# Start-up ordering between the identity scratch and the bias load, and the shared seven-buffer SBUF pool across the phases of a float32r Strassen-Winograd LoRA linear

A Trainium2 kernel in raw Bass, reviewed for correctness before it was run.

## The reference

~~~python
import numpy as np
import jax
import jax.numpy as jnp
def _softmax(x, axis=-1):
    return jax.nn.softmax(x, axis=axis)
def _gelu(x):
    return jax.nn.gelu(x, approximate=True)
def _silu(x):
    return jax.nn.silu(x)
def _sigmoid(x):
    return jax.nn.sigmoid(x)
def _layernorm(x, axis=-1, eps=1e-05):
    m = jnp.mean(x, axis=axis, keepdims=True)
    v = jnp.var(x, axis=axis, keepdims=True)
    return (x - m) / jnp.sqrt(v + eps)
def _scatter_add(tgt, idx, src, axis=0):
    return tgt.at[idx].add(src)
def _segment_sum(src, seg, n):
    return jax.ops.segment_sum(src, seg, n)
kernel_name = 'mk_cond_resid_d1_seqx_r2_b7dd5e'
def setup_inputs(seed: int=0):
    np.random.seed(seed)
    _w = jnp.asarray
    def _rec_inputs():
        import jax
        import jax.numpy as jnp
        _rk = jax.random.key(seed)
        x = -0.000125 + 0.9999 * jax.random.normal(jax.random.fold_in(_rk, 1), (32, 128, 2048), jnp.float32)
        _lenS = 128 - jax.random.randint(jax.random.fold_in(_rk, 7), (32,), 0, max(1, 128 // 4) + 1, jnp.int32)
        _lenS2 = 128 - jax.random.randint(jax.random.fold_in(_rk, 8), (32,), 0, max(1, 128 // 4) + 1, jnp.int32)
        itok_B_6_15 = jax.random.randint(jax.random.fold_in(_rk, 11), (32,), 6, 16, jnp.int32)
        return (x, itok_B_6_15)
    x, itok_B_6_15 = _rec_inputs()
    def _L0_cond_setup():
        import jax, jax.numpy as jnp
        import numpy as np
        B, S, D_IN, D_OUT = (4, 1024, 2048, 2048)
        RANK, MAX_LORAS = (16, 32)
        key = jax.random.key(seed)
        ks = jax.random.split(key, 6)
        x = jax.random.normal(ks[0], (B, S, D_IN), dtype=jnp.float32)
        adapter_ids = jax.random.randint(ks[1], (B,), 0, MAX_LORAS)
        base_weight = jax.random.normal(ks[2], (D_OUT, D_IN), dtype=jnp.float32) * D_IN ** (-0.5)
        base_bias = jax.random.normal(ks[3], (D_OUT,), dtype=jnp.float32) * 0.01
        lora_A_w = jax.random.normal(ks[4], (MAX_LORAS, RANK, D_IN), dtype=jnp.float32) * D_IN ** (-0.5)
        lora_B_w = jax.random.normal(ks[5], (MAX_LORAS, D_OUT, RANK), dtype=jnp.float32) * RANK ** (-0.5)
        return {'x': x, 'adapter_ids': adapter_ids, 'base_weight': base_weight, 'base_bias': base_bias, 'lora_A_w': lora_A_w, 'lora_B_w': lora_B_w}
    _L0_cond_all = _L0_cond_setup()
    _L0_cond_in = {k: v for k, v in _L0_cond_all.items() if k in ('base_weight', 'base_bias', 'lora_A_w', 'lora_B_w')}
    del _L0_cond_all
    return {'x': x, 'itok_B_6_15': itok_B_6_15, 'L0_cond_base_weight': _L0_cond_in['base_weight'], 'L0_cond_base_bias': _L0_cond_in['base_bias'], 'L0_cond_lora_A_w': _L0_cond_in['lora_A_w'], 'L0_cond_lora_B_w': _L0_cond_in['lora_B_w']}
def reference(x, itok_B_6_15, L0_cond_base_weight, L0_cond_base_bias, L0_cond_lora_A_w, L0_cond_lora_B_w):
    import jax
    import jax.numpy as jnp
    def _L0_cond_ref(x, adapter_ids, base_weight, base_bias, lora_A_w, lora_B_w):
        import jax, jax.numpy as jnp
        import numpy as np
        B, S, D_IN, D_OUT = (4, 1024, 2048, 2048)
        RANK, MAX_LORAS = (16, 32)
        result = jnp.einsum('bsd,od->bso', x, base_weight) + base_bias
        A = lora_A_w[adapter_ids]
        Bw = lora_B_w[adapter_ids]
        h = jnp.einsum('bsd,brd->bsr', x, A)
        lora_out = jnp.einsum('bsr,bor->bso', h, Bw)
        result = result + lora_out
        return result.astype(x.dtype)
    x = x + _L0_cond_ref(x, itok_B_6_15, L0_cond_base_weight, L0_cond_base_bias, L0_cond_lora_A_w, L0_cond_lora_B_w)
    return x
_drawn_inputs = setup_inputs
def setup_inputs(seed=0):
    import zlib
    import numpy as np
    out = dict(_drawn_inputs(seed))
    spreads = {}
    factors = {'L0_cond_base_bias': 8.0}
    for name, (base, spread) in spreads.items():
        noise = np.random.default_rng([zlib.crc32(name.encode()), seed]).standard_normal(out[name].shape)
        drawn = base * np.exp(spread * noise) if base else spread * noise
        out[name] = jnp.asarray(drawn.astype(out[name].dtype))
    for name, factor in factors.items():
        out[name] = (out[name] * factor).astype(out[name].dtype)
    return out
~~~

## The kernel before

This version failed with a data race:

~~~text
RaceCondition: Single-core race (core 0)
WRITE(pool_54) without proper synchronization with prior op READ(pool_54) which is Pool instruction #8, but this WRITE is only synchronized with Pool instructions through #4. The current op is SDMA packets on HWDGE queue of SP (qSPDynamicHW) engines 0,1,2,3,4,5,6,7,8,9,10,11,12,13,14,15 (#29 on engine 0).
Prior Instruction I-5856 :  PL TensorCopy wait:S[eye_filled]>=2 out=[dt.float32r@eye_63_set:[[128, 128], [1, 128]]] in=[dt.float32@pool_54_set+6144:[[7168, 128], [1, 128]]]  update:S[eye_filled]++1
Current Instruction I-169 :  SP DMACopy out=[dt.float32@pool_54_set+6144:[[7168, 16], [1, 128]]] in=[dt.float32@bias_set:[[128, 16], [1, 128]]] queue=qSPDynamicHW mode=Copy oob_is_err=True cce_op=AluOpType.bypass single_packet=False ant_dge_precooked=True  update:S[pool_in6]+=16
~~~

~~~python
from collections import namedtuple
from contextlib import ExitStack
import numpy as np
import concourse.bass as bass
from concourse import mybir
from concourse.alu_op_type import AluOpType as ALU
P = 128
SEQS = 32
ROWS = 128
D_IN = 2048
D_OUT = 2048
RANK = 16
ADAPTERS = 32
CHUNKS = D_IN // P
KC = CHUNKS // 2
HALF = D_OUT // 2
BANK = 512
TILES = SEQS // 2
PAIRS = TILES // 2
PEELED = PAIRS - 2
SLOTS = 12
AHEAD = SLOTS - KC
AC = 2 * RANK
A_AT = (0, AC + HALF)
WIDE = AC + HALF + AC
BANKS_A = 3
COLS_A = (HALF + AC) // BANKS_A
H_BANK = (0, BANKS_A - 1)
H_AT = (0, COLS_A - AC)
DMA = 16
P1, P2, P6, P5, P4, P7, P3 = PHASES = range(7)
H_PHASES = (P1, P2, P5, P4)
LORA_PHASES = (P2, P4, P7, P3)
H_ENDS = (P2, P4)
SUM_PHASES = (P6, P7, P3)
ADD_PHASES = (P2, P5, P4)
S1, S2 = 0, 1
MAIN = {P1: (0, 0), P2: (0, 1), P6: (1, 0), P5: S1, P4: (1, 1), P7: (0, 0), P3: (0, 1)}
MORE = {P6: ((1, 1), (0, 0)), P7: ((1, 0),), P3: (S2,)}
MORE_AT = {P6: ((2, 4), (3, 5)), P7: ((3,), (5,)), P3: ((3,), (5,))}
OUT_AT = {P2: ((6,), (2,)), P5: ((2, 3), (4, 5)), P4: ((2,), (4,)), P7: ((2,), (4,)), P3: ((2,), (4,))}
B_AT = 6
PREP_AT = (2, 3, 4, 5)
BUFFERS = 7
PIECES = (None,) + tuple((half, q) for half in range(2) for q in range(4))
PIECE_IN = {P1: range(5), P6: range(5, 9)}
COLS_B = 3 * RANK + 2
TURN_AFTER, LORA_AFTER = 1, 2
Tile = namedtuple("Tile", "ph i j")
def after(tile, d):
    at = tile.j + d
    i, j = tile.i + at // 2, at % 2
    if isinstance(i, int) and not 0 <= i < PAIRS:
        return Tile(tile.ph + i // PAIRS, i % PAIRS, j)
    return Tile(tile.ph, i, j)
def row(tile):
    return 2 * tile.i + tile.j
def place(tile):
    return TILES * tile.ph + row(tile)
def nth(tile, phases):
    return TILES * phases.index(tile.ph) + row(tile)
def is_first(tile):
    return isinstance(tile.i, int) and tile.i == 0 and tile.j == 0
def is_last(tile):
    return isinstance(tile.i, int) and tile.i == PAIRS - 1 and tile.j == 1
def sums_by(tile):
    before = TILES * sum(len(MORE[ph]) for ph in SUM_PHASES if ph < tile.ph)
    return before + len(MORE.get(tile.ph, ())) * (row(tile) if tile.ph in SUM_PHASES else 0)
def loads_before(ph):
    n = [0] * BUFFERS
    for q in range(ph):
        n[0] += PAIRS
        n[1] += PAIRS
        if q == P1:
            for b in PREP_AT:
                n[b] += PAIRS
        n[B_AT] += len(PIECE_IN.get(q, ()))
        for at in (MORE_AT.get(q), OUT_AT.get(q)):
            if at:
                for j in range(2):
                    for b in at[j]:
                        n[b] += PAIRS
    return n
def stores_before(ph):
    n = [0] * BUFFERS
    for q in range(ph):
        if q == P1:
            for b in PREP_AT:
                n[b] += PAIRS
        if q == P6:
            for b in (0, 1, 2, 3):
                n[b] += PAIRS
        if q in (P2, P5, P7, P3):
            for j in range(2):
                for b in OUT_AT[q][j]:
                    n[b] += PAIRS
    return n
LOADS = [loads_before(ph) for ph in range(len(PHASES) + 1)]
STORES = [stores_before(ph) for ph in range(len(PHASES) + 1)]
def pieces(ph, j):
    if ph not in H_PHASES:
        return [(o, 0, BANK, o * BANK) for o in range(2)]
    found, out = [], 0
    for o in range(BANKS_A):
        low = AC if (j == 0 and o == 0) else 0
        n = COLS_A - AC if o == H_BANK[j] else COLS_A
        found.append((o, low, n, out))
        out += n
    return found
def slot(ph, k):
    return (KC * ph + k) % SLOTS
def slot_runs(ph):
    first = slot(ph, 0)
    n = min(KC, SLOTS - first)
    return [(first, 0, n)] + ([(0, n, KC - n)] if n < KC else [])
def piece_at(tile):
    n = tile.i - 1
    return PIECE_IN[tile.ph][n] if tile.ph in PIECE_IN and 0 <= n < len(PIECE_IN[tile.ph]) else None
def lora_kernel(nc, xT, x, wT, bias, aT, bT, ids, w_sums, s_sums, u4, bias_rows, b_stacks, out):
    f32, f32r = mybir.dt.float32, mybir.dt.float32r
    COPY = mybir.ActivationFunctionType.Copy
    ctx = ExitStack()
    with ctx:
        slab_at = (nc.sbuf_base + 31) // 32 * 32
        SLAB = (nc.sbuf_usable_end - slab_at) // 32 * 32
        ctx.enter_context(nc.sbuf_tensor("slab", [P, SLAB], mybir.dt.uint8))
        spot = [slab_at]
        def at(name, shape, dt, offset=None):
            o = spot[0] if offset is None else offset
            if offset is None:
                spot[0] += 4 * int(np.prod(shape[1:]))
                assert spot[0] <= slab_at + SLAB, spot[0] - slab_at - SLAB
            return nc.alloc_sbuf_tensor_at(name, shape, dt, offset=o)
        w_hi = at("w_hi", [P, SLOTS, WIDE], f32r)
        w_raw_at = spot[0]
        w_lo = at("w_lo", [P, SLOTS, HALF], f32r)
        w_raw = at("w_raw", [P, SLOTS, HALF], f32, offset=w_raw_at)
        x_hi = at("x_hi", [P, 2, KC, ROWS], f32r)
        x_lo = at("x_lo", [P, 2, KC, ROWS], f32r)
        pool = at("pool", [P, BUFFERS, HALF], f32)
        keep = at("keep", [P, TILES * HALF], f32)
        b_stack = at("b_stack", [P, 2, HALF], f32r)
        a_raw = at("a_raw", [P, 2, CHUNKS, RANK], f32)
        h_part = at("h_part", [P, TILES * AC], f32)
        h_keep = at("h_keep", [P, SEQS * RANK], f32)
        h_sum = at("h_sum", [P, AC], f32)
        h_cols = at("h_cols", [P, AC + AC], f32r)
        h_stack = at("h_stack", [P, ROWS], f32r)
        eye = at("eye", [P, P], f32r)
        ids_sb = at("ids_sb", [1, SEQS], mybir.dt.int32)
        eye_raw = pool[:, B_AT, 0:P]
        acc = [ctx.enter_context(nc.psum_tensor(f"acc{j}", [P, BANKS_A, BANK], f32)) for j in range(2)]
        turned = ctx.enter_context(nc.psum_tensor("turned", [P, BANK], f32))
        def sem(name):
            return ctx.enter_context(nc.semaphore(name))
        ids_in = sem("ids_in")
        first_in = [[sem(f"first_in{j}_{g}") for g in range(4)] for j in range(2)]
        pool_in = [sem(f"pool_in{b}") for b in range(BUFFERS)]
        pool_out = [sem(f"pool_out{b}") for b in range(BUFFERS)]
        keep_out = sem("keep_out")
        w_in = [sem(f"w_in{s}") for s in range(SLOTS)]
        a_in = [sem(f"a_in{j}") for j in range(2)]
        b_in = [sem(f"b_in{j}") for j in range(2)]
        eye_filled = sem("eye_filled")
        ready = sem("ready")
        first_hi = sem("first_hi")
        first_lo = sem("first_lo")
        x_summed = sem("x_summed")
        x_hi_done = sem("x_hi_done")
        x_lo_done = sem("x_lo_done")
        w_hi_done = sem("w_hi_done")
        w_lo_done = sem("w_lo_done")
        w_summed = sem("w_summed")
        a_taken = sem("a_taken")
        a_hi_done = sem("a_hi_done")
        a_ready = sem("a_ready")
        piece_hi_done = sem("piece_hi_done")
        piece_split = sem("piece_split")
        piece_out = sem("piece_out")
        bias_spread = sem("bias_spread")
        out_added = sem("out_added")
        h_paired = sem("h_paired")
        h_summed = sem("h_summed")
        h_hi_done = sem("h_hi_done")
        h_cols_ready = sem("h_cols_ready")
        h_turned = sem("h_turned")
        h_ready = sem("h_ready")
        chunk_used = sem("chunk_used")
        summed = sem("summed")
        lora_done = sem("lora_done")
        acc_read = sem("acc_read")
        p7_kept = sem("p7_kept")
        block = ctx.enter_context(nc.Block())
        def x_raw(j):
            return pool[:, j].rearrange("p (k r) -> p k r", k=KC)
        def x_count(tile):
            return place(tile) - 1
        def used_up(ph, k):
            return (TILES * ph + TILES - 1) * (KC - AHEAD) + k + 1
        def seq_of(tile, rows):
            return rows * TILES + row(tile)
        def h_at(tile):
            return (seq_of(tile, 1 if tile.ph in (P4, P7) else 0)) * RANK
        def whole_of(tile):
            if tile.ph in LORA_PHASES:
                return lora_done, nth(tile, LORA_PHASES) + 1
            return summed, place(tile) + 1
        def piece_of(n, what):
            return what[0:2 * KC, 0:P] if n == 0 else what
        @block.sync
        def _(sp):
            def adapter_of(seq):
                return sp.value_load(ids_sb[0:1, bass.ds(seq, 1)], min_val=0, max_val=ADAPTERS - 1)
            def block_of(tile, which):
                if which in (S1, S2):
                    return s_sums[which, bass.ds(row(tile), 1)].rearrange("o p (k r) -> o p k r", k=KC)
                rows, half = which
                return xT[bass.ds(seq_of(tile, rows), 1), :, half * KC:(half + 1) * KC]
            def load_x(tile):
                ph, i, j = tile
                if place(tile) < 4:
                    sp.wait_ge(first_lo, 7 + j)
                else:
                    sp.wait_ge(x_lo_done, x_count(tile) - 2)
                if ph in (P6, P5) and STORES[ph][j] + (i if ph == P6 else 0):
                    sp.wait_ge(pool_out[j], DMA * (STORES[ph][j] + (i if ph == P6 else 0)))
                if ph == P5:
                    b = MORE_AT[P6][j][0]
                    sp.wait_ge(pool_out[b], DMA * (STORES[P6][b] + i + 1))
                sp.dma_start(x_raw(j), block_of(tile, MAIN[ph])).then_inc(pool_in[j], DMA)
                if ph not in SUM_PHASES:
                    return
                for n, (which, b) in enumerate(zip(MORE[ph], MORE_AT[ph][j])):
                    stored = STORES[ph][b] + (i if ph == P6 and n == 0 else 0)
                    if stored:
                        sp.wait_ge(pool_out[b], DMA * stored)
                    if sums_by(tile) - len(MORE[ph]) > 0:
                        sp.wait_ge(x_summed, sums_by(tile) - len(MORE[ph]))
                    sp.dma_start(pool[:, b].rearrange("p (k r) -> p k r", k=KC),
                                 block_of(tile, which)).then_inc(pool_in[b], DMA)
            def store_sums(tile):
                _, i, j = tile
                for n, b in enumerate((MORE_AT[P6][j][0], j)):
                    sp.wait_ge(x_summed, sums_by(tile) + n + 1)
                    sp.dma_start(s_sums[n, bass.ds(row(tile), 1)], pool[:, b]).then_inc(pool_out[b], DMA)
            def load_a(tile):
                n = nth(tile, H_PHASES)
                adapter = adapter_of(seq_of(tile, 0 if tile.ph in (P1, P2) else 1))
                if not (isinstance(n, int) and n < 2):
                    sp.wait_ge(a_ready, n - 1)
                if tile.ph == P4:
                    sp.dma_start(a_raw[:, tile.j], aT[bass.ds(adapter, 1)]).then_inc(a_in[tile.j], DMA)
                else:
                    half = 1 if tile.ph == P2 else 0
                    sp.dma_start(a_raw[:, tile.j, 0:KC],
                                 aT[bass.ds(adapter, 1), :, half * KC:(half + 1) * KC]).then_inc(a_in[tile.j], DMA)
            def load_b(tile):
                ph, i, j = tile
                n = nth(tile, LORA_PHASES)
                adapter = adapter_of(seq_of(tile, 0 if ph in (P2, P3) else 1))
                if n == 0:
                    sp.wait_ge(bias_spread, 2 * DMA)
                if n < 2:
                    sp.wait_ge(piece_out, DMA * (2 + 3 * 4))
                elif ph == P4 and i == 0:
                    sp.wait_ge(piece_out, DMA * (2 + 3 * 8))
                if n >= 2:
                    sp.wait_ge(lora_done, n - 1)
                half = 0 if ph in (P2, P4) else 1
                sp.dma_start(b_stack[0:COLS_B, j].bitcast(f32), b_stacks[bass.ds(adapter, 1), half]).then_inc(b_in[j], DMA)
            def load_piece(n):
                if n:
                    sp.wait_ge(piece_split, n)
                if n == 0:
                    what = bias
                else:
                    half, q = PIECES[n]
                    what = bT[8 * q:8 * q + 8, :, half * HALF:(half + 1) * HALF].rearrange("a r n -> (a r) n")
                if n == PIECE_IN[P6][0]:
                    sp.wait_ge(pool_out[B_AT], DMA * STORES[P6][B_AT])
                sp.dma_start(piece_of(n, pool[:, B_AT]), what).then_inc(pool_in[B_AT], DMA)
            def store_piece(n):
                sp.wait_ge(piece_split, n + 1)
                if n == 0:
                    for part in range(2):
                        sp.dma_start(bias_rows[part], piece_of(n, b_stack[:, part]).bitcast(f32)).then_inc(piece_out, DMA)
                    return
                half, q = PIECES[n]
                for first, part in ((0, 0), (RANK, 0), (2 * RANK, 1)):
                    sp.dma_start(b_stacks[8 * q:8 * q + 8, half, first:first + RANK],
                                 b_stack[:, part].bitcast(f32)).then_inc(piece_out, DMA)
            def spread_bias():
                sp.wait_ge(piece_out, 2 * DMA)
                for half in range(2):
                    rows = bias_rows[:, half * KC:(half + 1) * KC].rearrange("q p n -> q (p n)")
                    sp.dma_start(b_stacks[:, half, 3 * RANK:COLS_B],
                                 rows.rearrange("(o q) n -> o q n", o=1).to_broadcast([ADAPTERS, 2, HALF])
                                 ).then_inc(bias_spread, DMA)
            def load_out(tile):
                ph, i, j = tile
                if ph not in OUT_AT:
                    return
                t = row(tile)
                if is_first(tile):
                    if ph == P5:
                        sp.wait_ge(x_summed, sums_by(tile))
                    if ph == P7:
                        sp.wait_ge(out_added, nth(Tile(P4, 0, 0), ADD_PHASES) + TILES)
                if ph == P2 and i == 0 and j == 0:
                    sp.wait_ge(piece_split, len(PIECE_IN[P1]))
                if ph == P4:
                    sp.wait_ge(out_added, nth(tile, ADD_PHASES) - 1)
                whats = {P2: [x[bass.ds(t, 1), :, 0:HALF]],
                         P5: [x[bass.ds(TILES + t, 1), :, HALF:], x[bass.ds(t, 1), :, HALF:]],
                         P4: [x[bass.ds(TILES + t, 1), :, 0:HALF]],
                         P7: [u4[0, bass.ds(t, 1)]],
                         P3: [u4[1, bass.ds(t, 1)]]}[ph]
                for b, what in zip(OUT_AT[ph][j], whats):
                    n = STORES[ph][b] + (i if ph != P4 else 0)
                    if not (isinstance(n, int) and n == 0):
                        sp.wait_ge(pool_out[b], DMA * n)
                    sp.dma_start(pool[:, b], what).then_inc(pool_in[b], DMA)
            def store(tile):
                ph, i, j = tile
                if ph not in (P2, P5, P7, P3):
                    return
                t = row(tile)
                sp.wait_ge(acc_read, place(tile) + 1)
                wheres = {P2: [out[bass.ds(t, 1), :, 0:HALF]],
                          P5: [u4[0, bass.ds(t, 1)], u4[1, bass.ds(t, 1)]],
                          P7: [out[bass.ds(TILES + t, 1), :, HALF:]],
                          P3: [out[bass.ds(t, 1), :, HALF:]]}[ph]
                for b, where in zip(OUT_AT[ph][j], wheres):
                    sp.dma_start(where, pool[:, b]).then_inc(pool_out[b], DMA)
                if ph == P7:
                    sp.dma_start(out[bass.ds(TILES + t, 1), :, 0:HALF],
                                 keep[:, bass.ds(t * HALF, HALF)]).then_inc(keep_out, DMA)
            def load_w(ph, k):
                if ph == P1:
                    what = wT[0, k]
                elif ph == P2:
                    what = wT[0, KC + k]
                elif ph == P3:
                    what = wT[1, KC + k]
                else:
                    what = w_sums[ph - P6, k]
                sp.dma_start(w_raw[:, slot(ph, k)], what).then_inc(w_in[slot(ph, k)], DMA)
            def load_w_first(ph):
                if ph == P6:
                    for b in PREP_AT:
                        sp.wait_ge(pool_out[b], DMA * PAIRS)
                if ph >= 2:
                    sp.wait_ge(summed, TILES * (ph - 1))
                for k in range(AHEAD):
                    load_w(ph, k)
            def load_w_rest(ph):
                for k in range(AHEAD, KC):
                    sp.wait_ge(chunk_used, used_up(ph - 1, k - AHEAD))
                    load_w(ph, k)
            def prep_load(i):
                for b, (half, k) in zip(PREP_AT, ((0, 0), (1, 0), (1, KC), (0, KC))):
                    if not (isinstance(i, int) and i == 0):
                        sp.wait_ge(pool_out[b], DMA * i)
                    sp.dma_start(pool[:, b], wT[half, bass.ds(k + i, 1)]).then_inc(pool_in[b], DMA)
            def prep_store(i):
                sp.wait_ge(w_summed, 4 * i + 4)
                for b, which in zip(PREP_AT, (1, 3, 0, 2)):
                    sp.dma_start(w_sums[which, bass.ds(i, 1)], pool[:, b]).then_inc(pool_out[b], DMA)
            def step(tile):
                ph, i, j = tile
                one, two = after(tile, 1), after(tile, 2)
                if two.ph < len(PHASES):
                    load_x(two)
                    if two.ph in H_PHASES:
                        load_a(two)
                load_out(tile)
                if ph == P1 and j == 1:
                    prep_load(i)
                if j == 0 and piece_at(tile) is not None:
                    load_piece(piece_at(tile))
                if is_last(tile) and one.ph < len(PHASES):
                    load_w_rest(one.ph)
                if one.ph == P6:
                    store_sums(one)
                if place(tile):
                    store(after(tile, -1))
                if one.ph in LORA_PHASES:
                    load_b(one)
                if j == 0 and (place(tile) - 2) // 2 in range(PAIRS):
                    prep_store((place(tile) - 2) // 2)
                if j == 0 and i > 0 and piece_at(Tile(ph, i - 1, 0)) is not None:
                    store_piece(piece_at(Tile(ph, i - 1, 0)))
                if tile == Tile(P1, 3, 0):
                    spread_bias()
            def first_group(j, g):
                s = slice(2 * g, 2 * g + 2)
                sp.dma_start(x_raw(j)[:, s], xT[j, :, s]).then_inc(first_in[j][g], DMA)
            sp.dma_start(ids_sb[:], ids).then_inc(ids_in, DMA)
            first_group(0, 0)
            load_w(P1, 0)
            sp.wait_ge(ids_in, DMA)
            load_a(Tile(P1, 0, 0))
            first_group(1, 0)
            load_w(P1, 1)
            load_a(Tile(P1, 0, 1))
            for g in range(1, 4):
                first_group(0, g)
                first_group(1, g)
                load_w(P1, 2 * g)
                load_w(P1, 2 * g + 1)
            step(Tile(P1, 0, 0))
            step(Tile(P1, 0, 1))
            for ph in PHASES:
                if ph != P1:
                    step(Tile(ph, 0, 0))
                    step(Tile(ph, 0, 1))
                for i in range(1, PEELED):
                    for j in range(2):
                        step(Tile(ph, i, j))
                if ph + 1 < len(PHASES):
                    load_w_first(ph + 1)
                for i in range(PEELED, PAIRS):
                    for j in range(2):
                        step(Tile(ph, i, j))
            store(Tile(P3, PAIRS - 1, 1))
            sp.wait_ge(keep_out, DMA * TILES)
            for b in range(BUFFERS):
                if STORES[-1][b]:
                    sp.wait_ge(pool_out[b], DMA * STORES[-1][b])
        @block.scalar
        def _(act):
            def x_high(tile):
                ph, i, j = tile
                if ph in SUM_PHASES:
                    act.wait_ge(x_summed, sums_by(tile) + len(MORE[ph]))
                else:
                    act.wait_ge(pool_in[j], DMA * (LOADS[ph][j] + i))
                act.wait_ge(summed, place(tile) - 1)
                nc.scalar.activation(x_hi[:, j], x_raw(j), COPY).then_inc(x_hi_done, 1)
            def w_high(ph, k):
                s = slot(ph, k)
                act.wait_ge(w_in[s], DMA * ((KC * ph + k) // SLOTS + 1))
                nc.scalar.activation(w_hi[:, s, AC:AC + HALF], w_raw[:, s], COPY).then_inc(w_hi_done, 1)
            def a_high(tile):
                ph, i, j = tile
                n = nth(tile, H_PHASES)
                if ph == P4:
                    act.wait_ge(a_taken, row(tile) + 1)
                else:
                    act.wait_ge(a_in[j], DMA * (PAIRS * H_PHASES.index(ph) + i + 1))
                if not (isinstance(n, int) and n < 2):
                    act.wait_ge(summed, place(tile) - 1)
                runs = slot_runs(ph)
                for s, k, m in runs:
                    did = nc.scalar.activation(w_hi[:, s:s + m, A_AT[j]:A_AT[j] + RANK], a_raw[:, j, k:k + m], COPY)
                did.then_inc(a_hi_done, 1)
            def piece_high(n):
                act.wait_ge(pool_in[B_AT], DMA * (LOADS[P1 if n < 5 else P6][B_AT] + (n if n < 5 else n - 5) + 1))
                if n:
                    act.wait_ge(piece_out, DMA * (2 + 3 * (n - 1)))
                if n == PIECE_IN[P6][0]:
                    act.wait_ge(lora_done, TILES)
                nc.scalar.activation(piece_of(n, b_stack[:, 0]), piece_of(n, pool[:, B_AT]),
                                     COPY).then_inc(piece_hi_done, 1)
            def h_high(tile):
                n = nth(tile, LORA_PHASES)
                if tile.ph in H_ENDS:
                    act.wait_ge(h_summed, TILES * H_ENDS.index(tile.ph) + row(tile) + 1)
                if n:
                    act.wait_ge(h_turned, n)
                elif n == 0:
                    act.wait_ge(ready, 1)
                h = h_keep[:, bass.ds(h_at(tile), RANK)].rearrange("p (c r) -> p c r", c=1)
                nc.scalar.activation(h_cols[:].rearrange("p (c r) -> p c r", c=2)[:, :, 0:RANK],
                                     h.to_broadcast([P, 2, RANK]), COPY).then_inc(h_hi_done, 1)
            def h_out(tile):
                n = nth(tile, LORA_PHASES)
                act.wait_ge(h_turned, n + 1)
                if n:
                    act.wait_ge(lora_done, n)
                nc.scalar.activation(h_stack[0:COLS_B], turned[0:COLS_B, 0:ROWS], COPY).then_inc(h_ready, 1)
            def step(tile):
                ph, i, j = tile
                back, one = after(tile, -1), after(tile, 1)
                if place(tile) and back.ph in H_ENDS:
                    h_high(back)
                if one.ph < len(PHASES):
                    x_high(one)
                    if one.ph in H_PHASES:
                        a_high(one)
                if place(tile) and back.ph in LORA_PHASES:
                    h_out(back)
                if is_first(tile) and place(tile):
                    for k in range(KC - 2, KC):
                        w_high(ph, k)
                if ph in (P7, P3):
                    h_high(tile)
                if j == 1 and piece_at(tile) is not None:
                    piece_high(piece_at(tile))
                if i >= PEELED and ph + 1 < len(PHASES):
                    w_high(ph + 1, row(tile) - 2 * PEELED)
                if is_last(tile) and ph + 1 < len(PHASES):
                    for k in range(AHEAD, KC - 2):
                        w_high(ph + 1, k)
            def first_high(j, g):
                act.wait_ge(first_in[j][g], DMA)
                s = slice(2 * g, 2 * g + 2)
                nc.scalar.activation(x_hi[:, j, s], x_raw(j)[:, s], COPY).then_inc(first_hi, 1)
            first_high(0, 0)
            a_high(Tile(P1, 0, 0))
            w_high(P1, 0)
            first_high(1, 0)
            a_high(Tile(P1, 0, 1))
            w_high(P1, 1)
            for g in range(1, 4):
                first_high(0, g)
                first_high(1, g)
                w_high(P1, 2 * g)
                w_high(P1, 2 * g + 1)
            for ph in PHASES:
                for i in range(PAIRS):
                    for j in range(2):
                        if place(Tile(ph, i, j)):
                            step(Tile(ph, i, j))
            h_out(Tile(P3, PAIRS - 1, 1))
        @block.vector
        def _(dve):
            def x_low(tile):
                j = tile.j
                dve.wait_ge(x_hi_done, x_count(tile))
                nc.vector.tensor_tensor(x_lo[:, j], x_raw(j), x_hi[:, j], ALU.subtract).then_inc(x_lo_done, 1)
            def w_low(ph, k):
                s = slot(ph, k)
                dve.wait_ge(w_hi_done, KC * ph + k + 1)
                nc.vector.tensor_tensor(w_lo[:, s], w_raw[:, s], w_hi[:, s, AC:AC + HALF],
                                        ALU.subtract).then_inc(w_lo_done, 1)
            def a_low(tile):
                ph, i, j = tile
                dve.wait_ge(a_hi_done, nth(tile, H_PHASES) + 1)
                hi = A_AT[j]
                for s, k, m in slot_runs(ph):
                    did = nc.vector.tensor_tensor(w_hi[:, s:s + m, hi + RANK:hi + AC], a_raw[:, j, k:k + m],
                                                  w_hi[:, s:s + m, hi:hi + RANK], ALU.subtract)
                did.then_inc(a_ready, 1)
            def piece_low(n):
                dve.wait_ge(piece_hi_done, n + 1)
                nc.vector.tensor_tensor(piece_of(n, b_stack[:, 1]), piece_of(n, pool[:, B_AT]),
                                        piece_of(n, b_stack[:, 0]), ALU.subtract).then_inc(piece_split, 1)
            def sum_x(tile):
                ph, i, j = tile
                dve.wait_ge(pool_in[j], DMA * (LOADS[ph][j] + i))
                for b in MORE_AT[ph][j]:
                    dve.wait_ge(pool_in[b], DMA * (LOADS[ph][b] + i + 1))
                if ph == P6:
                    s1, more = MORE_AT[P6][j]
                    nc.vector.tensor_tensor(pool[:, s1], pool[:, j], pool[:, s1], ALU.add).then_inc(x_summed, 1)
                    dve.wait_ge(x_summed, sums_by(tile) + 1)
                    nc.vector.tensor_tensor(pool[:, j], pool[:, s1], pool[:, more],
                                            ALU.subtract).then_inc(x_summed, 1)
                else:
                    b = MORE_AT[ph][j][0]
                    nc.vector.tensor_tensor(pool[:, j], pool[:, j], pool[:, b], ALU.subtract).then_inc(x_summed, 1)
            def h_of(j):
                return acc[j][:, H_BANK[j], H_AT[j]:H_AT[j] + AC]
            def h_total(tile):
                n = TILES * H_ENDS.index(tile.ph) + row(tile)
                dve.wait_ge(summed, place(tile) + 1)
                dve.wait_ge(acc_read, TILES * (P1 if tile.ph == P2 else P5) + row(tile) + 1)
                nc.vector.tensor_tensor(h_sum[:], h_of(tile.j), h_part[:, bass.ds(row(tile) * AC, AC)],
                                        ALU.add).then_inc(h_paired, 1)
                dve.wait_ge(h_paired, n + 1)
                nc.vector.tensor_tensor(h_keep[:, bass.ds(h_at(tile), RANK)], h_sum[:, 0:RANK], h_sum[:, RANK:AC],
                                        ALU.add).then_inc(h_summed, 1)
            def h_low(tile):
                n = nth(tile, LORA_PHASES)
                dve.wait_ge(h_hi_done, n + 1)
                nc.vector.tensor_tensor(h_cols[:, RANK:AC], h_keep[:, bass.ds(h_at(tile), RANK)], h_cols[:, 0:RANK],
                                        ALU.subtract).then_inc(h_cols_ready, 1)
            def keep_sums(tile):
                dve.wait_ge(summed, place(tile) + 1)
                rows = keep[:, bass.ds(row(tile) * HALF, HALF)]
                nc.vector.tensor_tensor(rows, acc[tile.j][:, 0:2].rearrange("p b n -> p (b n)"), rows,
                                        ALU.add).then_inc(p7_kept, 1)
            def read_out(tile):
                ph, i, j = tile
                t = row(tile)
                dve.wait_ge(*whole_of(tile))
                if ph in ADD_PHASES:
                    dve.wait_ge(out_added, nth(tile, ADD_PHASES) + 1)
                if ph in (P7, P3):
                    b = OUT_AT[ph][j][0]
                    dve.wait_ge(pool_in[b], DMA * (LOADS[ph][b] + i + 1))
                if ph in (P1, P5):
                    nc.vector.tensor_copy(h_part[:, bass.ds(t * AC, AC)], h_of(j))
                if ph in H_PHASES:
                    parts = [(acc[j][:, o, low:low + n], first, n) for o, low, n, first in pieces(ph, j)]
                else:
                    parts = [(acc[j][:, 0:2].rearrange("p b n -> p (b n)"), 0, HALF)]
                for sums, first, n in parts:
                    to = keep[:, bass.ds(t * HALF + first, n)]
                    if ph == P1:
                        did = nc.vector.tensor_copy(to, sums)
                    if ph in (P6, P4):
                        did = nc.vector.tensor_tensor(to, sums, to, ALU.add)
                    if ph in (P2, P5, P7, P3):
                        for b in OUT_AT[ph][j]:
                            rows = pool[:, b, first:first + n]
                            did = nc.vector.tensor_tensor(rows, sums, rows, ALU.add)
                did.then_inc(acc_read, 1)
            def step(tile):
                ph, i, j = tile
                back, one = after(tile, -1), after(tile, 1)
                if place(tile) and back.ph in H_ENDS:
                    h_total(back)
                    h_low(back)
                if place(tile) and back.ph == P7:
                    keep_sums(back)
                if one.ph in SUM_PHASES:
                    sum_x(one)
                elif one.ph < len(PHASES):
                    x_low(one)
                if one.ph in H_PHASES and one.ph < len(PHASES):
                    a_low(one)
                if is_first(tile) and place(tile):
                    for k in range(KC - 2, KC):
                        w_low(ph, k)
                if place(tile):
                    read_out(back)
                if one.ph in SUM_PHASES:
                    x_low(one)
                if ph in (P7, P3):
                    h_low(tile)
                if j == 1 and piece_at(tile) is not None:
                    piece_low(piece_at(tile))
                if i >= PEELED and ph + 1 < len(PHASES):
                    w_low(ph + 1, row(tile) - 2 * PEELED)
                if is_last(tile) and ph + 1 < len(PHASES):
                    for k in range(AHEAD, KC - 2):
                        w_low(ph + 1, k)
            def first_low_part(j, g):
                dve.wait_ge(first_hi, 2 * g + j + 1)
                s = slice(2 * g, 2 * g + 2)
                nc.vector.tensor_tensor(x_lo[:, j, s], x_raw(j)[:, s], x_hi[:, j, s],
                                        ALU.subtract).then_inc(first_lo, 1)
            first_low_part(0, 0)
            a_low(Tile(P1, 0, 0))
            w_low(P1, 0)
            first_low_part(1, 0)
            a_low(Tile(P1, 0, 1))
            w_low(P1, 1)
            for g in range(1, 4):
                first_low_part(0, g)
                first_low_part(1, g)
                w_low(P1, 2 * g)
                w_low(P1, 2 * g + 1)
            for ph in PHASES:
                for i in range(PAIRS):
                    for j in range(2):
                        if place(Tile(ph, i, j)):
                            step(Tile(ph, i, j))
            read_out(Tile(P3, PAIRS - 1, 1))
        @block.gpsimd
        def _(gp):
            def prep(i):
                b11, b12, b22, b21 = PREP_AT
                for b in PREP_AT:
                    gp.wait_ge(pool_in[b], DMA * (i + 1))
                for n, (to, one, two) in enumerate(((b11, b12, b11), (b12, b22, b12), (b22, b22, b11),
                                                    (b21, b21, b22))):
                    if n:
                        gp.wait_ge(w_summed, 4 * i + n)
                    nc.gpsimd.tensor_tensor(pool[:, to], pool[:, one], pool[:, two],
                                            ALU.subtract).then_inc(w_summed, 1)
            def add_out(tile):
                ph, i, j = tile
                kept = keep[:, bass.ds(row(tile) * HALF, HALF)]
                gp.wait_ge(acc_read, TILES * (P1 if ph == P2 else P6) + row(tile) + 1)
                for b in OUT_AT[ph][j]:
                    gp.wait_ge(pool_in[b], DMA * (LOADS[ph][b] + i + 1))
                    to = kept if ph == P4 else pool[:, b]
                    did = nc.gpsimd.tensor_tensor(to, pool[:, b], kept, ALU.add)
                did.then_inc(out_added, 1)
            def take_a(tile):
                j = tile.j
                gp.wait_ge(a_in[j], DMA * (PAIRS * H_PHASES.index(P4) + tile.i + 1))
                nc.gpsimd.tensor_tensor(a_raw[:, j, 0:KC], a_raw[:, j, KC:], a_raw[:, j, 0:KC],
                                        ALU.subtract).then_inc(a_taken, 1)
            def step(tile):
                ph, i, j = tile
                two = after(tile, 2)
                if two.ph == P4:
                    take_a(two)
                if ph in ADD_PHASES:
                    add_out(tile)
                if ph == P1 and j == 1:
                    prep(i)
            nc.gpsimd.memset(eye_raw, 0.0).then_inc(eye_filled, 1)
            gp.wait_ge(eye_filled, 1)
            nc.gpsimd.affine_select(out=eye_raw, in_=eye_raw, compare_op=ALU.not_equal, fill=1.0, base=0,
                                    pattern=[[-1, P]], channel_multiplier=1).then_inc(eye_filled, 1)
            gp.wait_ge(eye_filled, 2)
            nc.gpsimd.tensor_copy(eye[:], eye_raw).then_inc(eye_filled, 1)
            nc.gpsimd.memset(h_cols[:].bitcast(f32), 0.0).then_inc(eye_filled, 1)
            gp.wait_ge(eye_filled, 4)
            nc.gpsimd.memset(h_cols[:, 3 * RANK:COLS_B].bitcast(f32), 1.0).then_inc(eye_filled, 1)
            gp.wait_ge(eye_filled, 5)
            gp.nop().then_inc(ready, 1)
            for ph in PHASES:
                for i in range(PAIRS):
                    for j in range(2):
                        step(Tile(ph, i, j))
        @block.tensor
        def _(pe):
            def with_hi(ph, j, k, part):
                xs = (x_hi, x_lo)[part][:, j, k]
                s = slot(ph, k)
                if ph in H_PHASES:
                    base = (0, AC)[j]
                    for o in range(BANKS_A):
                        mm = nc.tensor.matmul(acc[j][:, o, 0:COLS_A], xs,
                                              w_hi[:, s, base + o * COLS_A:base + (o + 1) * COLS_A],
                                              start=(k == 0 and part == 0),
                                              stop=(k == KC - 1 and part == 1 and o == H_BANK[j]))
                else:
                    for o in range(2):
                        mm = nc.tensor.matmul(acc[j][:, o], xs, w_hi[:, s, AC + o * BANK:AC + (o + 1) * BANK],
                                              start=(k == 0 and part == 0), stop=False)
                return mm
            def with_lo(ph, j, k):
                end = k == KC - 1
                for o, low, n, first in pieces(ph, j):
                    mm = nc.tensor.matmul(acc[j][:, o, low:low + n], x_hi[:, j, k],
                                          w_lo[:, slot(ph, k), first:first + n], start=False,
                                          stop=end and ph not in LORA_PHASES,
                                          skip_group_check=end and ph in H_PHASES and o == H_BANK[j])
                return mm
            def chunk(tile, k):
                ph, _, j = tile
                pe.wait_ge(w_hi_done, KC * ph + k + 1)
                with_hi(ph, j, k, 0)
                with_hi(ph, j, k, 1)
                pe.wait_ge(w_lo_done, KC * ph + k + 1)
                mm = with_lo(ph, j, k)
                if k < KC - AHEAD:
                    mm.then_inc(chunk_used, 1)
                if k == KC - 1:
                    mm.then_inc(summed, 1)
            def turn(tile):
                n = nth(tile, LORA_PHASES)
                pe.wait_ge(h_cols_ready, n + 1)
                if not (isinstance(n, int) and n == 0):
                    pe.wait_ge(h_ready, n)
                nc.tensor.matmul(turned[0:COLS_B, 0:ROWS], h_cols[:, 0:COLS_B], eye[:],
                                 start=True, stop=True).then_inc(h_turned, 1)
            def low_rank(tile):
                ph, _, j = tile
                n = nth(tile, LORA_PHASES)
                pe.wait_ge(b_in[j], DMA * (PAIRS * LORA_PHASES.index(ph) + tile.i + 1))
                if ph == P7:
                    pe.wait_ge(p7_kept, row(tile) + 1)
                pe.wait_ge(h_ready, n + 1)
                for o, low, m, first in pieces(ph, j):
                    mm = nc.tensor.matmul(acc[j][:, o, low:low + m], h_stack[0:COLS_B], b_stack[0:COLS_B, j, first:first + m],
                                          start=False, stop=True,
                                          skip_group_check=(ph in H_PHASES and o == H_BANK[j]))
                mm.then_inc(lora_done, 1)
            def begin(tile):
                ph, i, j = tile
                pe.wait_ge(x_lo_done, x_count(tile))
                pe.wait_ge(acc_read, place(tile) - 1)
                if ph in H_PHASES:
                    pe.wait_ge(a_ready, nth(tile, H_PHASES) + 1)
            def whole(tile):
                back = after(tile, -1)
                begin(tile)
                for k in range(KC):
                    chunk(tile, k)
                    if back.ph in LORA_PHASES and k == TURN_AFTER:
                        turn(back)
                    if back.ph in LORA_PHASES and k == LORA_AFTER:
                        low_rank(back)
            for k in range(KC):
                for j in range(2):
                    if k == 0:
                        pe.wait_ge(a_ready, j + 1)
                    if k % 2 == 0:
                        pe.wait_ge(first_lo, k + j + 1)
                    chunk(Tile(P1, 0, j), k)
            for ph in PHASES:
                if ph != P1:
                    if ph == P2:
                        pe.wait_ge(ready, 1)
                    for j in range(2):
                        whole(Tile(ph, 0, j))
                with pe.Fori(1, PAIRS) as i:
                    for j in range(2):
                        whole(Tile(ph, i, j))
            turn(Tile(P3, PAIRS - 1, 1))
            low_rank(Tile(P3, PAIRS - 1, 1))
def kernel(x, itok_B_6_15, L0_cond_base_weight, L0_cond_base_bias, L0_cond_lora_A_w, L0_cond_lora_B_w):
    import concourse.bacc as bacc
    from concourse.bass_utils import run_bass_kernel_spmd
    def laid(a):
        return np.ascontiguousarray(a)
    x = np.asarray(x)
    w = np.asarray(L0_cond_base_weight)
    a = np.asarray(L0_cond_lora_A_w)
    b = np.asarray(L0_cond_lora_B_w)
    arrays = {
        "xT": laid(x.reshape(SEQS, ROWS, CHUNKS, P).transpose(0, 3, 2, 1)),
        "x": laid(x),
        "wT": laid(w.reshape(2, HALF, CHUNKS, P).transpose(0, 2, 3, 1)),
        "bias": laid(np.asarray(L0_cond_base_bias).reshape(2 * KC, P)),
        "aT": laid(a.reshape(ADAPTERS, RANK, CHUNKS, P).transpose(0, 3, 2, 1)),
        "bT": laid(b.transpose(0, 2, 1)),
        "ids": laid(np.asarray(itok_B_6_15).reshape(1, SEQS)),
    }
    nc = bacc.Bacc("TRN2", target_bir_lowering=False, num_devices=1, dynamic_dma_scratch_size=1024)
    aps = [nc.dram_tensor(name, v.shape, mybir.dt.from_np(v.dtype), kind="ExternalInput").ap()
           for name, v in arrays.items()]
    w_sums = nc.dram_tensor("w_sums", (4, KC, P, HALF), mybir.dt.float32, kind="Internal").ap()
    s_sums = nc.dram_tensor("s_sums", (2, TILES, P, HALF), mybir.dt.float32, kind="Internal").ap()
    bias_rows = nc.dram_tensor("bias_rows", (2, 2 * KC, P), mybir.dt.float32, kind="Internal").ap()
    b_stacks = nc.dram_tensor("b_stacks", (ADAPTERS, 2, COLS_B, HALF), mybir.dt.float32, kind="Internal").ap()
    u4 = nc.dram_tensor("u4", (2, TILES, P, HALF), mybir.dt.float32, kind="Internal").ap()
    out = nc.dram_tensor("out", (SEQS, ROWS, D_OUT), mybir.dt.float32, kind="ExternalOutput").ap()
    lora_kernel(nc, *aps, w_sums, s_sums, u4, bias_rows, b_stacks, out)
    r = run_bass_kernel_spmd(nc, [arrays], core_ids=[0])
    return r.results[0]["out"]
~~~

## The change

The kernel computes x plus the base linear plus the per-sequence LoRA in seven Strassen-Winograd products. It splits fp32 operands into high and low float32r parts and stages much of its data through seven SBUF pool buffers. The identity used to turn h is first built by the Pool engine in `pool[:, B_AT, 0:P]`, which is also the buffer for the bias and LoRA-B pieces. The change makes the first piece load wait for `ready`, which Pool raises after it has copied the identity out and filled `h_cols`.

~~~diff
--- before.py
+++ after.py
@@ -271,8 +271,9 @@
             def load_piece(n):
                 if n:
                     sp.wait_ge(piece_split, n)
                 if n == 0:
+                    sp.wait_ge(ready, 1)
                     what = bias
                 else:
                     half, q = PIECES[n]
                     what = bT[8 * q:8 * q + 8, :, half * HALF:(half + 1) * HALF].rearrange("a r n -> (a r) n")
~~~

## The check

The check is the build for the chip, then a run in the instruction-level simulator with its race detector on. The run must end, and the outputs must be finite and agree with the reference within bounds. The ways it can end:

A. it passes
B. a data race: two accesses to the same memory (SBUF, PSUM or DRAM) that nothing orders, a PSUM bank conflict among them
C. a semaphore race: a wait that different increments can meet, or an increment or clear that is not ordered with a wait and can change what the wait sees
D. deadlock or hang: instructions wait on each other for ever, whether the build finds the cycle, the simulator stops, or the run times out
E. NaN or inf turns up in an output or on the way
F. wrong values: finite, but they differ from the reference by more than the check allows
G. a read of memory that was never written or still holds another tile's data, or an access out of bounds
H. the build refuses the kernel: no space, an operand or instruction that the hardware rules do not allow, or a check of the builder such as low-precision accumulation
I. the chip stops the program with an error

## The review, before the run

**The changed lines.** `eye_raw` lives in pool[6]. Pool's `tensor_copy(eye[:], eye_raw)` and the two `h_cols` memsets raise `eye_filled` to 5. Pool waits for 5, and only then does `gp.nop().then_inc(ready, 1)` run. `load_piece(0)` in step (P1,1,0) now waits for that, so the reported write after read is ordered. Pool's start-up needs nothing from SP, so this wait adds no cycle.

**pool[6] afterwards.**
- Pieces 1 to 4 each wait `piece_split` n.
- P2's first `load_out` waits `piece_split` 5.
- P6's first piece waits `pool_out[6]` at 8 stores, all of which come from P2. Safe.

**b_stack and piece_out.**
- `piece_high(n)` waits for 2+3(n-1) stores.
- `load_b` waits for 14 DMAs and for `bias_spread`.
- `spread_bias` waits for 2 DMAs after piece 1's stores are issued. Those stores needed `piece_split` 2, which itself followed `piece_out` 32, so no other increment can meet that wait.

**Weights.** Slot (8·ph+k)%12 is reloaded after `used_up(ph-1, k-AHEAD)` or after `summed`. `w_lo` aliases `w_raw` exactly, element for element. Safe.

**x and A operands.** `load_x` waits for the `x_lo_done` of tile t-2. `x_high` and `a_high` wait for `summed` place-1. Safe.

**PSUM.** The accumulators and `turned` take seven banks. `begin` waits `acc_read` place-1. `h_total` reads the h bank before `low_rank` can write it, through `h_summed`, `h_hi_done`, `h_cols_ready`, `h_turned` and `h_ready`. These accesses are ordered.

**Prep buffers 2 to 5 in P1.** `prep_load(i)` waits for i stores and `prep_store(i)` waits `w_summed` 4i+4. Pool waits between its four dependent subtractions. Eight stores per buffer; the last is issued in step (P2,0,0). Safe.

**Numerics.** The signs agree: T1, T3, T2 and -T4 go to `w_sums` 1, 3, 0, 2. The h_hi/h_lo/h_hi rows match b_hi/b_hi/b_lo, and two rows of ones carry the bias.

**Least trusted: buffer 2 at the turn from P2 to P6.** `OUT_AT[P2]` is `((6,), (2,))`, so every odd P2 tile uses pool[2] for its output. `MORE_AT[P6]` is `((2, 4), (3, 5))`, so every even P6 tile loads A22 into pool[2].

`STORES[P6][2]` is 8 prep stores plus 8 P2 stores, which is 16. `load_x(Tile(P6,0,0))` therefore runs `sp.wait_ge(pool_out[b], DMA * stored)` with the value 256.

SP makes that call at the top of step (P2,7,0), because `load_x(two)` runs two tiles ahead and is the first statement of `step`. The store of (P2,i,1) is issued by `store(after(tile, -1))` in step (P2,i+1,0). On reaching the wait, SP has issued P2 stores for i = 0 to 5 only. That is 8+6 = 14 stores, so `pool_out[2]` can reach at most 224.

The two missing stores both come later on the same SP stream. The store of (P2,6,1) is further down this same step, and the store of (P2,7,1) is in step (P6,0,0). The load for tile (P2,7,1) into pool[2] has not been issued either. No other instruction raises `pool_out[2]` before then; `store_sums` does so only later and also from SP.

SP therefore waits on its own future. Pool then starves on `pool_in[6]` for (P2,7,0). DVE, ACT and PE starve behind `out_added`, `acc_read` and `b_in`.

The other phase turns do not show this. P7's and P3's extra buffers 3 and 5 were last stored by P5, long before. P5's output loads come after all P6 stores have been issued.

The earlier run stopped in step (P1,1,0), so it never exercised this wait. No unordered pair turned up in P1 or P2 that would be reported first.

Chances: A 3%, B 4%, C 1%, D 89%, E 0.5%, F 1%, G 0.5%, H 0.5%, I 0.5%.

Forecast: D

## The result

The version deadlocked.

~~~text
DeadlockException: Deadlock detected!
simulate(): machine quiescent with 41 timeline(s) still parked — deadlock:
  core 0 I-1092: parked on SemWait { wait: SyncWait { sync_type: semaphore, id: 118, ant_name: Some("pool_out2"), wait_mode: sem_ge_imm, wait_value: Some(256), wait_reg: None }, receive_overhead_ns: 0 }
  core 0 I-3594: parked on SemWait { wait: SyncWait { sync_type: semaphore, id: 144, ant_name: Some("x_summed"), wait_mode: sem_ge_imm, wait_value: Some(2), wait_reg: None }, receive_overhead_ns: 4 }
  core 0 I-4760: parked on SemWait { wait: SyncWait { sync_type: semaphore, id: 111, ant_name: Some("pool_in2"), wait_mode: sem_ge_imm, wait_value: Some(272), wait_reg: None }, receive_overhead_ns: 11 }
  core 0 I-5995: parked on SemWait { wait: SyncWait { sync_type: semaphore, id: 115, ant_name: Some("pool_in6"), wait_mode: sem_ge_imm, wait_value: Some(208), wait_reg: None }, receive_overhead_ns: 35 }
  core 0 I-5997: parked on DeviceAcquire { device: Engine { engine: Pool, component: WAIT_STAGE }, role: OTHER, parts: DeviceParts { mask: 65535, mode: 0 } }
  core 0 I-6905: parked on DeviceAcquire { device: Engine { engine: PE, component: WAIT_STAGE }, role: OTHER, parts: DeviceParts { mask: 65535, mode: 0 } }
  core 0 I-6905: parked on SemWait { wait: SyncWait { sync_type: semaphore, id: 163, ant_name: Some("h_ready"), wait_mode: sem_ge_reg, wait_value: None, wait_reg: Some("PE_tmp_6883") }, receive_overhead_ns: 29 }
  core 0 I-6906: parked on DeviceAcquire { device: Engine { engine: PE, component: WAIT_STAGE }, role: OTHER, parts: DeviceParts { mask: 65535, mode: 0 } }
  core 0 I-6907: parked on DeviceAcquire { device: Engine { engine: PE, component: WAIT_STAGE }, role: OTHER, parts: DeviceParts { mask: 65535, mode: 0 } }
  core 0 I-6909: parked on DeviceAcquire { device: Engine { engine: PE, component: WAIT_STAGE }, role: OTHER, parts: DeviceParts { mask: 65535, mode: 0 } }
  core 0 I-6910: parked on DeviceAcquire { device: Engine { engine: PE, component: WAIT_STAGE }, role: OTHER, parts: DeviceParts { mask: 65535, mode: 0 } }
  core 0 I-6911: parked on DeviceAcquire { device: Engine { engine: PE, component: WAIT_STAGE }, role: OTHER, parts: DeviceParts { mask: 65535, mode: 0 } }
  core 0 I-6912: parked on DeviceAcquire { device: Engine { engine: PE, component: WAIT_STAGE }, role: OTHER, parts: DeviceParts { mask: 65535, mode: 0 } }
  core 0 I-6913: parked on DeviceAcquire { device: Engine { engine: PE, component: WAIT_STAGE }, role: OTHER, parts: DeviceParts { mask: 65535, mode: 0 } }
[cut]
~~~

## The repair

A later version passed the same check. Against the failing version:

~~~diff
--- before.py
+++ after.py
@@ -37,8 +37,8 @@
 S1, S2 = 0, 1
 MAIN = {P1: (0, 0), P2: (0, 1), P6: (1, 0), P5: S1, P4: (1, 1), P7: (0, 0), P3: (0, 1)}
 MORE = {P6: ((1, 1), (0, 0)), P7: ((1, 0),), P3: (S2,)}
-MORE_AT = {P6: ((2, 4), (3, 5)), P7: ((3,), (5,)), P3: ((3,), (5,))}
-OUT_AT = {P2: ((6,), (2,)), P5: ((2, 3), (4, 5)), P4: ((2,), (4,)), P7: ((2,), (4,)), P3: ((2,), (4,))}
+MORE_AT = {P6: ((2, 4), (3, 4)), P7: ((3,), (5,)), P3: ((3,), (5,))}
+OUT_AT = {P2: ((6,), (5,)), P5: ((2, 3), (4, 5)), P4: ((2,), (4,)), P7: ((2,), (4,)), P3: ((2,), (4,))}
 B_AT = 6
 PREP_AT = (2, 3, 4, 5)
 BUFFERS = 7
@@ -234,8 +234,9 @@
                     stored = STORES[ph][b] + (i if ph == P6 and n == 0 else 0)
                     if stored:
                         sp.wait_ge(pool_out[b], DMA * stored)
-                    if sums_by(tile) - len(MORE[ph]) > 0:
-                        sp.wait_ge(x_summed, sums_by(tile) - len(MORE[ph]))
+                    read = sums_by(tile) - (0 if ph == P6 else 1)
+                    if read > 0 and not (ph == P6 and n == 0):
+                        sp.wait_ge(x_summed, read)
                     sp.dma_start(pool[:, b].rearrange("p (k r) -> p k r", k=KC),
                                  block_of(tile, which)).then_inc(pool_in[b], DMA)
             def store_sums(tile):
@@ -550,8 +551,8 @@
             def sum_x(tile):
                 ph, i, j = tile
                 dve.wait_ge(pool_in[j], DMA * (LOADS[ph][j] + i))
-                for b in MORE_AT[ph][j]:
-                    dve.wait_ge(pool_in[b], DMA * (LOADS[ph][b] + i + 1))
+                for n, b in enumerate(MORE_AT[ph][j]):
+                    dve.wait_ge(pool_in[b], DMA * (LOADS[ph][b] + (row(tile) if ph == P6 and n == 1 else i) + 1))
                 if ph == P6:
                     s1, more = MORE_AT[P6][j]
                     nc.vector.tensor_tensor(pool[:, s1], pool[:, j], pool[:, s1], ALU.add).then_inc(x_summed, 1)
@@ -732,7 +733,7 @@
                 for o, low, n, first in pieces(ph, j):
                     mm = nc.tensor.matmul(acc[j][:, o, low:low + n], x_hi[:, j, k],
                                           w_lo[:, slot(ph, k), first:first + n], start=False,
-                                          stop=end and ph not in LORA_PHASES,
+                                          stop=end and (ph not in LORA_PHASES or ph == P7),
                                           skip_group_check=end and ph in H_PHASES and o == H_BANK[j])
                 return mm
             def chunk(tile, k):
@@ -763,7 +764,7 @@
                 for o, low, m, first in pieces(ph, j):
                     mm = nc.tensor.matmul(acc[j][:, o, low:low + m], h_stack[0:COLS_B], b_stack[0:COLS_B, j, first:first + m],
                                           start=False, stop=True,
-                                          skip_group_check=(ph in H_PHASES and o == H_BANK[j]))
+                                          skip_group_check=ph == P7 or (ph in H_PHASES and o == H_BANK[j]))
                 mm.then_inc(lora_done, 1)
             def begin(tile):
                 ph, i, j = tile
~~~

## Which parts matter

Each of these was run through the same check:

- only the part of the repair at lines 40 to 41 (from `MORE_AT = {P6: ((2, 4), (3, 5)), P7: ((3,), (5,)), P3: ((3,), (5,))}`) of the failing version: failed with a data race ("RaceCondition: Single-core race (core 0) / WRITE(pool_54) without proper synchronization with prior op WRITE(pool_54) that updates pool_in4 to 144, but this WRITE only waited on pool_in4 >= 128. Both are SDMA packets (numbered per (queue, engine) ring, over the whole run, in the order their producers registered them): prior is packets on HWDGE queue of SP (qSPDynamicHW) engines 0,1,2,3,4,5,6,7,8,9,10,11,12,13,14,15 (#220 on engine 0); current is packets on HWDGE queue of SP (qSPDynamicHW) engines 0,1,2,3,4,5,6,7,8,9,10,11,12,13,14,15 (#226 on engine 0): ")
- the repair without its part at lines 237 to 238 (from `if sums_by(tile) - len(MORE[ph]) > 0:`) of the failing version: failed with a data race ("RaceCondition: Single-core race (core 0) / WRITE(pool_54) without proper synchronization with prior op WRITE(pool_54) that updates pool_in4 to 144, but this WRITE only waited on pool_in4 >= 128. Both are SDMA packets (numbered per (queue, engine) ring, over the whole run, in the order their producers registered them): prior is packets on HWDGE queue of SP (qSPDynamicHW) engines 0,1,2,3,4,5,6,7,8,9,10,11,12,13,14,15 (#220 on engine 0); current is packets on HWDGE queue of SP (qSPDynamicHW) engines 0,1,2,3,4,5,6,7,8,9,10,11,12,13,14,15 (#226 on engine 0): ")
- the repair without its part at lines 553 to 554 (from `for b in MORE_AT[ph][j]:`) of the failing version: failed with a data race ("RaceCondition: Single-core race (core 0) / READ(pool_54) without proper synchronization with prior op WRITE(pool_54) that updates pool_in4 to 176, but this READ only waited on pool_in4 >= 160. The prior op is SDMA packets on HWDGE queue of SP (qSPDynamicHW) engines 0,1,2,3,4,5,6,7,8,9,10,11,12,13,14,15 (#237 on engine 0). / Prior Instruction I-1144 :  SP DMACopy wait:S[x_summed]>=4 out=[dt.float32@pool_54_set+4096:[[7168, 128], [1, 1024]]] in=[dt.float32@xT_set+524288:[[2048, 128], [1, 1024]]] queue=qSPDynamicHW mode=Copy oob_is_err=True cce_op=AluOpType")
- only the part of the repair at lines 237 to 238 (from `if sums_by(tile) - len(MORE[ph]) > 0:`) of the failing version: deadlocked, as before
- only the part of the repair at lines 553 to 554 (from `for b in MORE_AT[ph][j]:`) of the failing version: deadlocked, as before
- only the part of the repair at lines 735 to 735 (from `stop=end and ph not in LORA_PHASES,`) of the failing version: deadlocked, as before

## Why

**The fault.** The P2 output buffers and the P6 input buffers overlap, and SP issues both the early load and the late store:

`MORE_AT = {P6: ((2, 4), (3, 5)), ...}` puts the A22 block of every even P6 tile in pool[2].

`OUT_AT = {P2: ((6,), (2,)), ...}` puts the output of every odd P2 tile in pool[2].

**Code order on SP.** The waiter comes first. `step` begins with `load_x(two)`, two tiles ahead, so step (P2,7,0) begins with `load_x(Tile(P6,0,0))`. For its first extra block it runs `sp.wait_ge(pool_out[b], DMA * stored)`. Here `stored` is `STORES[P6][2]`: 8 prep stores plus 8 P2 stores, so the wait is for 256.

The holders come later in the same stream. `store(after(tile, -1))` issues (P2,6,1) further down this step and (P2,7,1) in step (P6,0,0). At the wait SP has issued 8 prep stores and the P2 stores for i = 0 to 5. That is 14 stores, so `pool_out2` can reach only 224. SP waits on its own later instructions, and the tool shows `pool_out2` parked on 256.

**The other parked waits follow:**
- `pool_in6` at 208 is 13 loads, or 5 pieces plus 8. That is Pool's `add_out` for (P2,7,0), whose `load_out` comes after the stuck `load_x`.
- `pool_in2` at 272 is the 17th load, which DVE's `sum_x` for (P6,0,0) needs.
- `x_summed` at 2 is ACT's `x_high` for that tile.
- PE waits on `h_ready`. ACT's `h_out` stands after `x_high` in its step. The value is in a register, so the tile is not printed.

The added wait on `ready` is not the cause. The conflicting tables and the wait on `pool_out` were already in the version before, which stopped earlier on the race over `eye_raw`.

**The repair.** Lines 40 to 41 remove the deadlock. P2's odd outputs move to pool[5], and P6's extra blocks use only 2, 3 and 4. The `pool_out` counts at the first P6 loads are then the 8 prep stores, all issued by step (P2,0,0). Run alone, this part gets past the deadlock and fails with a race on `pool_in4`. It cures the deadlock: the `pool_out` waits at this turn no longer need a later SP store.

It leaves both P6 parities sharing pool[4], so two more parts are needed.
- Lines 237 to 238 make each load of pool[4] wait until the previous tile's sums are done. The old wait reached back two tiles. Without this part the run races, with a write that waited only for `pool_in4` at 128 against one that brings it to 144.
- Lines 553 to 554 count pool[4]'s loads by row. Without them the third P6 tile (i=1, j=0) waits for 160, which is 8+1+1 loads, while its own load is the 11th and brings 176. The quoted DMA's wait on `x_summed>=4` fits that tile.

Each of these two alone still deadlocks. They support the new layout and are not cures themselves.

**Not part of this fault.** The `stop` change for P7 at line 735 alone still deadlocks. The `skip_group_check` change in `low_rank` goes with it. `keep_sums` reads the P7 sums before `low_rank`, so these flags probably answer a PSUM group check, but no run above shows that failure or shows whether they are needed.

It is also not shown why the detector named the third P6 tile rather than the second. Nor is it shown whether dropping the `x_summed` wait for P6's first extra block matters.

## On a chip

The chip would hang as well: by the code, SP's in-order stream would stop at a wait that only its own later stores can meet, and the other engines would stall behind it. The Trainium skill's page on debugging hangs names unsatisfiable semaphore waits as a cause of kernel hangs, which end in an execution timeout.

## The review in hindsight

The forecast was right in both letter and place. The step that decided it was to turn `STORES[P6][2]` into 16 stores, or 256, and then count what SP had issued when it reached the wait: "That is 8+6 = 14 stores, so `pool_out[2]` can reach at most 224."

One detail was wrong. The review said "DVE, ACT and PE starve behind `out_added`, `acc_read` and `b_in`." The tool shows `pool_in2` at 272, `x_summed` at 2 and `h_ready`. DVE's `step` runs `sum_x(one)` before `read_out(back)`, and ACT's runs `x_high(one)` before `h_out(back)`. Reading those two functions in order would have given the true waits. Pool's wait was named correctly.

The PSUM paragraph did not discuss the read in `keep_sums` before the P7 group's `stop`, which the repair also touches. No run shows whether that matters.

## What to carry to other kernels

Where one queue both prefetches and stores, take each wait on a store semaphore, turn its target into a number, and count the stores already issued above it in that same queue. Do this at every phase turn where the buffer tables change, since a wait for a phase's full count can come before that phase's last stores. A fix for an early failure can uncover code that never ran, so the rest of the kernel needs the same count. When a repair makes two alternating tiles share one buffer, the reuse wait and the arrival count must move from every second tile to every tile.
